# A change to a kernel

A Trainium2 kernel in raw Bass. Each change is traced through the code before it is run; then its result is given, and at the end why.

## The inputs

The reference program's inputs, by name, type and shape:

~~~text
x: float32 [8, 128, 256]
ctx_2048: float32 [8, 128, 256]
L0_ffn_Wg: float32 [704, 256]
L0_ffn_Wu: float32 [704, 256]
L0_ffn_Wd: float32 [256, 704]
L0_ffn_Wr: float32 [8, 256]
L0_ffn_Ag: float32 [8, 16, 256]
L0_ffn_Bg: float32 [8, 704, 16]
L0_ffn_Au: float32 [8, 16, 256]
L0_ffn_Bu: float32 [8, 704, 16]
L0_ffn_Ad: float32 [8, 16, 704]
L0_ffn_Bd: float32 [8, 256, 16]
~~~

## The kernel

This version passes the check below. Parts that the changes do not touch are left out, as marked.

~~~python
from contextlib import ExitStack
import concourse.bass as bass
from concourse import mybir
F32 = mybir.dt.float32
F32R = mybir.dt.float32r
I32 = mybir.dt.int32
U32 = mybir.dt.uint32
ALU = mybir.AluOpType
ACT = mybir.ActivationFunctionType
AX = mybir.AxisListType
B, R, D = 8, 128, 256
H, HD = 8, 16
SCALE = float(HD) ** -0.5
F = 704
E, RANK = 8, 16
LORA = 2.0
EPS = 1e-5
NT = B * R
KD = D // 128
MT = (F + 127) // 128
TAIL = F - (MT - 1) * 128
C = 512
NC = NT // C
TC = C // 128
ORDER = [0, 2, 4, 6, 1, 3, 5, 7]
NQ = 3
NH = 4
LAG = 3
MAXROW = 96
RSQRT_SEED = 0x5F3759DF
RSQRT_STEPS = 12
PIECES = [("wr", KD * E), ("ag", KD * 128), ("au", KD * 128), ("wg", KD * MT * 128), ("wu", KD * (MT - 1) * 128),
          ("bg", MT * 128), ("bu", MT * 128), ("wd", MT * D), ("ad", MT * 128), ("bd", D)]
AT = {}
NW = 0
# ... lines 36 to 38 left out
WPARTS = 8
WP = NW // WPARTS
STACK_Q, STACK_K = (0, 0, 1), (0, 1, 0)
def parts_to(name):
    return -(-(AT[name] + dict(PIECES)[name]) // WP)
def xattn_lora_ffn_kernel(nc, x, ctx_in, ctxT, weights, sel, out):
# ... lines 45 to 48 left out
    scratch = nc.dram_tensor("scratch", [B, 4, R, D], F32, kind="Internal").ap()
    with ExitStack() as ctx:
        def sb(name, shape, dt=F32, to=None):
            return (to or ctx).enter_context(nc.sbuf_tensor(name, shape, dt))
        def sem(name):
            return ctx.enter_context(nc.semaphore(name))
        bank = [ctx.enter_context(nc.psum_tensor(f"bank{i}", [128, 512], F32)) for i in range(8)]
        S_BANK, ST_BANK, MAX_BANK, UZ_BANK = [bank[0], bank[1], bank[7]], bank[2:4], bank[4], bank[5:7]
        GU_BANK, O_BANK, D_BANK = [bank[0:2], bank[2:4]], bank[4:6], bank[6:8]
        LOGIT_BANK = [bank[4], bank[7]]
        Z_BANK = [[bank[0], bank[1]], [bank[3], bank[3]]]
        MASK_BANK = [[bank[4], bank[7], bank[4], bank[7]], [bank[3]] * 4]
# ... lines 61 to 80 left out
        Q = sb("Q", [128, NQ, H, D], F32R, to=att)
        K = sb("K", [128, NQ, H, D], F32R, to=att)
        V = sb("V", [128, 2, 2, H, 32], to=att)
        ones = sb("ones", [128, 2, 32], to=att)
        P = sb("P", [128, H, 2, D], to=att)
# ... lines 86 to 153 left out
        w_lo_done = sem("w_lo_done")
        ln2_stat = sem("ln2_stat")
        ln2_step = sem("ln2_step")
        xn_done = sem("xn_done")
        xT_ready = sem("xT_ready")
# ... lines 159 to 188 left out
        def W(part, name, at_col, n):
            a = AT[name] + at_col
            return (w_hi, w_lo)[part][:, a:a + n]
        PASSES = [(0, 0), (1, 0), (0, 1)]
        STAGES = [(m, kind) for m0 in range(0, MT, 2) for kind in range(3) for m in (m0, m0 + 1)]
        NS = len(STAGES)
        READ, CHOSEN, SELECTED = 2, 12, 18
        def group(b):
            return min(b, 2) if b < 4 else 3
        def repeated(i):
            return sels[:, i, :, :].rearrange("p t (e a) -> p (t e) a", a=1).to_broadcast([128, TC * E, RANK])
        def wide_out(i):
            return wide[:, i, :, :, :].rearrange("p t e r -> p (t e) r")
        def pair(xT, p):
            return xT[:, :, 256 * p:256 * (p + 1)].rearrange("p k (b t) -> p b k t", b=2)
        def turned(p):
            bk = MAX_BANK if p == 0 else bank[7]
            return bk[:, :].rearrange("p (b k t) -> p b k t", b=2, k=KD)
        @block.sync
        def _(sp):
            def load(dst, src, g, done):
                b0, b1 = ((0, 1), (1, 2), (2, 4), (4, B))[g]
                sp.dma_start(dst[:, b0:b1, :], src[:, b0:b1, :]).then_inc(done[g], 16)
            def write_k(b):
                sp.wait_ge(lo_k, b + 1)
                sp.dma_start(scratch[b, 2:4].rearrange("t p m -> p t m"), split[:, b % 2, 2:4, :].bitcast(F32))\
                    .then_inc(wrote_k[b % 2], 16)
            def write_q(b):
                sp.wait_ge(lo_q, b + 1)
                sp.dma_start(scratch[b, 0:2].rearrange("t p m -> p t m"), split[:, b % 2, 0:2, :].bitcast(F32))\
                    .then_inc(wrote_q[b % 2], 16)
            def stacks(b, buf, half0, halves, wrote, loaded):
                n = b % NQ
                if b >= NQ:
                    sp.wait_ge(st_ready, H * (b - NQ + 1))
                elif b == 0:
                    sp.wait_ge(c_zero0k if buf is K else c_zero0q, 1)
                else:
                    sp.wait_ge(c_zero, 2 * b)
                sp.wait_ge(wrote[b % 2], 16 * (b // 2 + 1))
                for i, half in enumerate(halves):
                    sp.dma_start(buf[HD * i:HD * (i + 1), n, :, :].bitcast(F32),
                                 scratch[b, half0 + half].rearrange("(h d) m -> d h m", d=HD)).then_inc(loaded[n], 16)
            def stack_k(b):
                stacks(b, K, 2, STACK_K, wrote_k, k_loaded)
                if 0 < b < NQ:
                    sp.wait_ge(c_sel, 1)
                    sp.dma_start(K[MAXROW:MAXROW + 16, b, :, :].bitcast(F32), K[MAXROW:MAXROW + 16, 0, :, :].bitcast(F32))\
                        .then_inc(s_sel[b], 16)
            def stack_q(b):
                stacks(b, Q, 0, STACK_Q, wrote_q, q_loaded)
            def load_weights(w):
                if w >= 2:
                    sp.wait_ge(w_lo_done, w - 1)
                sp.dma_start(w_raw[:, w % 2, :], weights[:, w * WP:(w + 1) * WP]).then_inc(s_w[w], 16)
# ... lines 244 to 284 left out
        def _(pool):
            def zero(buf, n, done):
                pool.memset(buf[:, n, :, :].bitcast(U32), 0).then_inc(done, 1)
            def low_k(b):
                if b >= 2:
                    pool.wait_ge(wrote_k[b % 2], 16 * (b // 2))
                pool.wait_ge(hi_k, b + 1)
                pool.tensor_tensor(split[:, b % 2, 3, :], c_sb[:, b, :], split[:, b % 2, 2, :].bitcast(F32),
                                   ALU.subtract).then_inc(lo_k, 1)
            def low_q(b):
                if b >= 2:
                    pool.wait_ge(wrote_q[b % 2], 16 * (b // 2))
                pool.wait_ge(hi_q, b + 1)
                pool.tensor_tensor(split[:, b % 2, 1, :], qf[:, b % 2, :], split[:, b % 2, 0, :].bitcast(F32),
                                   ALU.subtract).then_inc(lo_q, 1)
            def values(b):
                r = b % 2
                pool.wait_ge(s_ctxT[min(b // 2, 1)], 16)
                if b == 0:
                    pool.wait_ge(c_vzero, 1)
                if b >= 2:
                    pool.wait_ge(uz_done, 2 * (b - 1))
                src = ct_sb[:, b, :, :].rearrange("p k (g t c) -> p k g t c", t=2, c=HD)
                dst = V[:, r, :, :, :].rearrange("p k (g t) c -> p k g t c", t=2)
                pool.tensor_copy(dst[:, :, :, 0, 0:16], src[:, :, :, 0, :])
                pool.tensor_copy(dst[:, :, :, 1, 16:32], src[:, :, :, 1, :]).then_inc(v_ready, 1)
            def residual(b):
                pool.wait_ge(at_done, b + 1)
                if b == 0:
                    pool.wait_ge(c_sel, 1)
                pool.tensor_tensor(x1[:, b, :], x_sb[:, b, :], at[:, b % 2, :], ALU.add).then_inc(x1_done, 1)
            def low_w(w):
                cols = slice(w * WP, (w + 1) * WP)
                pool.wait_ge(w_hi_done, w + 1)
                pool.tensor_tensor(w_lo[:, cols], w_raw[:, w % 2, :], w_hi[:, cols].bitcast(F32),
                                   ALU.subtract).then_inc(w_lo_done, 1)
            def widen(c):
                pool.wait_ge(r_step, SELECTED * c + SELECTED)
                if c >= 1:
                    pool.wait_ge(mask_ready, 4 * c)
                for i in (2, 3):
                    pool.tensor_scalar(wide_out(i), repeated(i), LORA, None, ALU.mult).then_inc(wide_rest, 1)
            zero(Q, 0, c_zero0q)
            pool.memset(ident[:, :], 0.0).then_inc(c_ident, 1)
# ... lines 329 to 367 left out
        def _(act):
            def high_k(b):
                act.wait_ge(s_ctx[group(b)], 16)
                if b >= 2:
                    act.wait_ge(wrote_k[b % 2], 16 * (b // 2))
                act.activation(split[:, b % 2, 2, :], c_sb[:, b, :], ACT.Copy).then_inc(hi_k, 1)
            def high_q(b):
                if b >= 2:
                    act.wait_ge(wrote_q[b % 2], 16 * (b // 2))
                act.wait_ge(qf_ready, b + 1)
                act.activation(split[:, b % 2, 0, :], qf[:, b % 2, :], ACT.Copy).then_inc(hi_q, 1)
            def high_w(w):
                act.wait_ge(s_w[w], 16)
                act.activation(w_hi[:, w * WP:(w + 1) * WP], w_raw[:, w % 2, :], ACT.Copy).then_inc(w_hi_done, 1)
            def max_rows(b):
                act.wait_ge(mt_ready, b + 1)
                if b >= 2:
                    act.wait_ge(rows_loaded[b % 2], 16 * (b // 2))
                act.activation(mx_rows[:, b % 2, :], MAX_BANK[0:16, 0:D], ACT.Copy).then_inc(mt_copied, 1)
                act.wait_ge(mt_copied, b + 1)
                if b >= NQ:
                    act.wait_ge(st_ready, H * (b - NQ + 1))
                act.dma_start(Q[MAXROW:MAXROW + 16, b % NQ, :, :].bitcast(F32),
                              mx_rows[:, b % 2, :].bitcast(F32).rearrange("p (a m) -> p a m", a=1).to_broadcast([16, H, D]))\
                    .then_inc(rows_loaded[b % 2], 16)
            def exp(b, i):
                n = H * b + i
                act.wait_ge(st_ready, n + 1)
                if n >= H:
                    act.wait_ge(uz_done, n // 4 - 1)
                act.activation(P[:, n % H, :, :], ST_BANK[n % 2][:, :], ACT.Exp, scale=SCALE).then_inc(exp_done, 1)
            def high_x(p):
                act.wait_ge(xT_ready, p + 1)
                act.activation(pair(xT_hi, p), turned(p), ACT.Copy).then_inc(xT_hi_done, 1)
            def copy_logits(c):
                act.wait_ge(lT_ready, c + 1)
                if c >= 1:
                    act.wait_ge(logits_ready, c)
                act.activation(lT[:, :], LOGIT_BANK[c][0:E, :], ACT.Copy).then_inc(lT_copied, 1)
            def copy_z(c, j):
                act.wait_ge(z_ready, 2 * c + j + 1)
                if c >= 1:
                    act.wait_ge(z_masked, 4 * c)
                act.activation(z_raw[:, j, :], Z_BANK[c][j][:, :], ACT.Copy).then_inc(z_copied, 1)
            def exp_logits(c):
                act.wait_ge(r_step, SELECTED * c + READ)
                if c >= 1:
                    act.wait_ge(r_step, SELECTED * c)
                act.activation(pr[:, :, :], lg[:, :, :], ACT.Exp).then_inc(r_exp, 1)
            def high_z(c, k):
                act.wait_ge(z_masked, 4 * c + k + 1)
                act.activation(z_hi[:, c, k // 2, k % 2, :], z[:, k // 2, k % 2, :], ACT.Copy).then_inc(z_hi_done, 1)
            def copy_mask(c, k):
                act.wait_ge(mask_ready, 4 * c + 2 + k + 1)
                act.activation(weight_mask[:, c, k, :], MASK_BANK[c][2 + k][:, :], ACT.Copy).then_inc(mask_copied, 1)
            def gate(n):
                m, kind = STAGES[n % NS]
                p = TAIL if m == MT - 1 else 128
                act.wait_ge(gu_ready, n + 1)
                if n >= 2:
                    act.wait_ge(hid_done, n - 1)
                act.activation(silu[0:p, n % 2, :], GU_BANK[m % 2][0][0:p, :], ACT.Silu).then_inc(silu_done, 1)
            def high_h(n):
                m, kind = STAGES[n % NS]
                p = TAIL if m == MT - 1 else 128
                act.wait_ge(hid_done, n + 1)
                if n >= NH:
                    act.wait_ge(down_done, n - NH + 1)
                act.activation(h_hi[0:p, n % NH, :], hid[0:p, n % 3, :], ACT.Copy).then_inc(h_hi_done, 1)
            def high_a(c, o):
                n = 2 * c + o
                act.wait_ge(low_sum, n + 1)
                if c >= 1:
                    act.wait_ge(o_ready, 2 * c)
                half = slice(o * C // 2, (o + 1) * C // 2)
                act.activation(a_hi[:, half], low[:, 0, half], ACT.Copy).then_inc(a_hi_done, 1)
            high_k(0)
            high_k(1)
            high_q(0)
            act.wait_ge(c_zero0k, 1)
            act.wait_ge(s_sel[0], 16)
            act.activation(K[MAXROW:MAXROW + 16, 0, :, :], sel_sb[MAXROW:MAXROW + 16, :, :], ACT.Copy).then_inc(c_sel, 1)
            high_k(2)
            high_q(1)
            high_q(2)
            high_k(3)
            max_rows(0)
            high_q(3)
            for b in range(B):
                if b == B - 1:
                    high_x(1)
                for i in range(H):
                    exp(b, i)
                    if 1 <= b < B - 1 and i == 7:
                        high_w(b - 1)
                    if b == 0 and i == 3:
                        max_rows(1)
                    if i == 5:
                        if 1 <= b < B - 1:
                            max_rows(b + 1)
                        if b + 4 < B:
                            high_k(b + 4)
                            high_q(b + 4)
                    if b == 6 and i == 1:
                        high_x(0)
                    if b == B - 1 and i == 1:
                        copy_logits(0)
                    if b == B - 1 and i == 3:
                        copy_z(0, 0)
                        high_w(b - 1)
                        exp_logits(0)
                    if b == B - 1 and i == 5:
                        copy_z(0, 1)
            high_z(0, 0)
            high_z(0, 1)
            high_w(WPARTS - 1)
            gate(0)
            copy_mask(0, 0)
            high_z(0, 2)
            high_z(0, 3)
            high_h(0)
            gate(1)
            copy_mask(0, 1)
            for n in range(2, NC * NS):
                for step in (high_h, gate) if n in (NS, NC * NS - 1) else (gate, high_h):
                    step(n - (step is high_h))
                if n in (3, 5):
                    high_x(n // 2 + 1)
                if n == 6:
                    copy_logits(1)
                if n == 8:
                    exp_logits(1)
                if n in (12, 13):
                    copy_z(1, n - 12)
                if n == 15:
                    high_z(1, 0)
                    high_z(1, 1)
                if n == 16:
                    high_z(1, 2)
                    high_z(1, 3)
                if n == 17:
                    copy_mask(1, 0)
                if n == 18:
                    copy_mask(1, 1)
                if n == NS + 1:
                    high_a(0, 0)
                    high_a(0, 1)
            high_h(NC * NS - 1)
            high_a(NC - 1, 0)
            high_a(NC - 1, 1)
        @block.tensor
        def _(pe):
            def scores(b, i):
                n, q, h = H * b + i, b % NQ, ORDER[i]
                if i == 0:
                    pe.wait_ge(k_loaded[q], 16 * len(STACK_K) * (b // NQ + 1))
                    pe.wait_ge(q_loaded[q], 16 * len(STACK_Q) * (b // NQ + 1))
                if n >= 3:
                    pe.wait_ge(max_done, n - 2)
                for mh in range(2):
                    mm = pe.matmul(S_BANK[n % 3][:, mh * D:(mh + 1) * D], Q[0:96, q, h, mh * 128:(mh + 1) * 128],
                                   K[0:96, q, h, :], start=True, stop=True)
                mm.then_inc(s_ready, 1)
            def scoresT(b, i):
                n, q, h = H * b + i, b % NQ, ORDER[i]
                if i == 0:
                    if b < NQ:
                        if b == 0:
                            pe.wait_ge(c_sel, 1)
                        else:
                            pe.wait_ge(s_sel[b], 16)
                    pe.wait_ge(rows_loaded[b % 2], 16 * (b // 2 + 1))
                if n >= 2:
                    pe.wait_ge(exp_done, n - 1)
                rows = MAXROW + 16
                for nh in range(2):
                    mm = pe.matmul(ST_BANK[n % 2][:, nh * D:(nh + 1) * D], K[0:rows, q, h, nh * 128:(nh + 1) * 128],
                                   Q[0:rows, q, h, :], start=True, stop=True)
                mm.then_inc(st_ready, 1)
            def max_rows(b):
                pe.wait_ge(mx_lo, b + 1)
                if b >= 1:
                    pe.wait_ge(mt_copied, b)
                if b == B - 1:
                    pe.wait_ge(xT_hi_done, 1)
                    pe.wait_ge(xT_lo_done, 1)
                for mh in range(2):
                    mm = pe.matmul(MAX_BANK[0:16, mh * 128:(mh + 1) * 128],
                                   mx_split[:, b % 2, mh, :, :].bitcast(F32).rearrange("p a h -> p (a h)"),
                                   ident[:, :], start=True, stop=True)
                mm.then_inc(mt_ready, 1)
            def pv(b, s, halves=(0, 1)):
                if halves[0] == 0:
                    pe.wait_ge(exp_done, H * b + 4 * (s + 1))
                uz = UZ_BANK[b % 2]
                if s == 0 and halves[0] == 0:
                    pe.wait_ge(v_ready, b + 1)
                    if b >= 2:
                        pe.wait_ge(at_done, b - 1)
                for nh in halves:
                    for p in range(4):
                        pe.matmul(uz[32 * p:32 * p + 32, 0:D], V[:, b % 2, nh, 2 * p + s, :], P[:, 4 * s + p, nh, :],
                                  start=(s == 0 and nh == 0), stop=(s == 1 and nh == 1), skip_group_check=True)
                    for p in range(4):
                        mm = pe.matmul(uz[32 * p:32 * p + 32, D:2 * D], ones[:, s, :], P[:, 4 * s + p, nh, :],
                                       start=False, stop=(s == 1 and nh == 1), skip_group_check=True)
                if halves[-1] == 1:
                    mm.then_inc(uz_done, 1)
            def turn_x(p):
                pe.wait_ge(xn_done, 2 * p + 2)
                if p == 0:
                    pe.wait_ge(mt_copied, B - 1)
                if p == 1:
                    pe.wait_ge(max_done, H * B)
                if p == 2:
                    pe.wait_ge(mask_copied, 2)
                if p == 3:
                    pe.wait_ge(xT_hi_done, p)
                    pe.wait_ge(xT_lo_done, p)
                for b in (2 * p, 2 * p + 1):
                    for k in range(KD):
                        mm = pe.transpose(turned(p)[:, b % 2, k, :], xn2[:, b % 4, k * 128:(k + 1) * 128], ident[:, :])
                mm.then_inc(xT_ready, 1)
            pe.wait_ge(c_ident, 2)
            pe.wait_ge(c_ones, 2)
            xT = (xT_hi, xT_lo)
            def logits(c):
                pe.wait_ge(xT_hi_done, 2 * c + 2)
                pe.wait_ge(xT_lo_done, 2 * c + 2)
                if c == 0:
                    pe.wait_ge(w_lo_done, parts_to("wr"))
                    pe.wait_ge(mt_copied, B)
                for i, (wp, xp) in enumerate(PASSES):
                    for k in range(KD):
                        mm = pe.matmul(LOGIT_BANK[c][0:E, :], W(wp, "wr", k * E, E), xT[xp][:, k, c * C:(c + 1) * C],
                                       start=(i == 0 and k == 0), stop=(i == 2 and k == KD - 1))
                mm.then_inc(lT_ready, 1)
            def turn_logits(c):
                pe.wait_ge(lT_copied, c + 1)
                for t in range(TC):
                    mm = pe.matmul(LOGIT_BANK[c][:, t * E:(t + 1) * E], lT[:, t * 128:(t + 1) * 128], ident[0:E, 0:E],
                                   start=True, stop=True)
                mm.then_inc(logits_ready, 1)
            def z_rows(c, j):
                if c == 0:
                    pe.wait_ge(w_lo_done, parts_to("au"))
                    pe.wait_ge(max_done, H * B)
                elif j == 0:
                    pe.wait_ge(hid_done, 12)
                else:
                    pe.wait_ge(z_copied, 2 * c + 1)
                for i, (wp, xp) in enumerate(PASSES):
                    for k in range(KD):
                        mm = pe.matmul(Z_BANK[c][j][:, :], W(wp, ("ag", "au")[j], k * 128, 128),
                                       xT[xp][:, k, c * C:(c + 1) * C], start=(i == 0 and k == 0),
                                       stop=(i == 2 and k == KD - 1))
                mm.then_inc(z_ready, 1)
            def masks(c, i):
                if c == 0:
                    if i == 0:
                        pe.wait_ge(r_step, READ)
                    if i >= 2:
                        pe.wait_ge(z_masked, 2 * (i - 1))
                else:
                    if i == 0:
                        pe.wait_ge(z_copied, 2 * c + 2)
                    if i in (1, 2):
                        pe.wait_ge(z_masked, 4 * c + 2 * i)
                    if i == 3:
                        pe.wait_ge(mask_copied, 2 * c + 1)
                if i < 2:
                    pe.wait_ge(wide_first, 2 * c + i + 1)
                else:
                    pe.wait_ge(wide_rest, 2 * c + i - 1)
                for t in range(TC):
                    mm = pe.transpose(MASK_BANK[c][i][:, t * 128:(t + 1) * 128],
                                      wide[:, i, t, :, :].rearrange("p e r -> p (e r)"), ident[:, :])
                mm.then_inc(mask_ready, 1)
            def stage(c, i):
                m, kind = STAGES[i]
                n = NS * c + i
                g, u = GU_BANK[m % 2]
                if n < 2:
                    if n == 0:
                        pe.wait_ge(z_copied, 2)
                        pe.wait_ge(w_lo_done, parts_to("wu"))
                    else:
                        pe.wait_ge(exp_done, H * B)
                else:
                    pe.wait_ge(hid_done, n - 1)
                if c >= 1 and i == 1:
                    pe.wait_ge(mask_copied, 2 * c + 2)
                if n == 2:
                    pe.wait_ge(w_lo_done, parts_to("bu"))
                if i == 2:
                    pe.wait_ge(z_hi_done, 4 * c + 2)
                    pe.wait_ge(z_lo_done, 4 * c + 2)
                if i == 4:
                    pe.wait_ge(z_hi_done, 4 * c + 4)
                    pe.wait_ge(z_lo_done, 4 * c + 4)
                tail = m == MT - 1
                if kind == 0:
                    for wp, xp in PASSES:
                        for k in range(KD):
                            rhs = xT[xp][:, k, c * C:(c + 1) * C]
                            first = (wp, xp, k) == (0, 0, 0)
                            mm = pe.matmul(g[:, :], W(wp, "wg", (k * MT + m) * 128, 128), rhs,
                                           start=first, stop=False, skip_group_check=True)
                            if not tail:
                                mm = pe.matmul(u[:, :], W(wp, "wu", (k * (MT - 1) + m) * 128, 128), rhs,
                                               start=first, stop=False, skip_group_check=True)
                else:
                    for j, (name, to) in enumerate((("bg", g), ("bu", g if tail else u))):
                        for wp, zp in PASSES:
                            mm = pe.matmul(to[:, :], W(wp, name, m * 128, 128), (z_hi, z_lo)[zp][:, c, kind - 1, j, :],
                                           start=False, stop=(kind == 2), skip_group_check=True)
                mm.then_inc(gu_ready, 1)
            def down(c, i):
                m, kind = STAGES[i]
                n = NS * c + i
                s = n % NH
                pe.wait_ge(h_hi_done, n + 1)
                pe.wait_ge(h_lo_done, n + 1)
                if i == 0:
                    if c == 0:
                        pe.wait_ge(mask_copied, 1)
                        pe.wait_ge(at_done, B)
                        pe.wait_ge(w_lo_done, WPARTS)
                    else:
                        pe.wait_ge(y_done, 2 * c)
                if c == 0 and (m, kind) == (0, 2):
                    pe.wait_ge(r_step, SELECTED + READ)
                if c >= 1 and m == 0 and kind > 0:
                    pe.wait_ge(low_done, 3 * (c - 1) + (1, 3)[kind - 1])
                passes = [(0, h_hi), (1, h_hi)] if m == MT - 1 else [(0, h_hi), (1, h_hi), (0, h_lo)]
                for j, (wp, h) in enumerate(passes):
                    if kind == 0:
                        for t in range(TC):
                            mm = pe.matmul(O_BANK[t // 2][:, (t % 2) * D:(t % 2 + 1) * D],
                                           h[:, s, t * 128:(t + 1) * 128], W(wp, "wd", m * D, D),
                                           start=(m == 0 and j == 0 and t % 2 == 0), stop=False, skip_group_check=True)
                    else:
                        mm = pe.matmul(D_BANK[kind - 1][:, :], W(wp, "ad", m * 128, 128), h[:, s, :],
                                       start=(m == 0 and j == 0), stop=(m == MT - 1 and j == len(passes) - 1))
                mm.then_inc(down_done, 1)
            def lora_out(c, o):
                pe.wait_ge(a_hi_done, 2 * c + o + 1)
                for wp, a in ((0, a_hi), (1, a_hi), (0, a_lo)):
                    if a is a_lo:
                        pe.wait_ge(a_lo_done, 2 * c + o + 1)
                    for t in (2 * o, 2 * o + 1):
                        mm = pe.matmul(O_BANK[o][:, (t % 2) * D:(t % 2 + 1) * D], a[:, t * 128:(t + 1) * 128],
                                       W(wp, "bd", 0, D), start=False, stop=True, skip_group_check=True)
                mm.then_inc(o_ready, 1)
            for i in range(H):
                scores(0, i)
            max_rows(0)
            for i in range(H):
                scores(1, i)
            for i in range(H):
                if i == 5:
                    pv(0, 0, (0,))
                scoresT(0, i)
                if i == 3:
                    max_rows(1)
                if i >= 5:
                    scores(2, i - 5)
            scores(2, 3)
            pv(0, 0, (1,))
            for b in range(1, B - 1):
                scoresT(b, 0)
                scores(b + 1, 4)
                scoresT(b, 1)
                scores(b + 1, 5)
                pv(b - 1, 1, (0,))
                if b == 6:
                    turn_x(0)
                scoresT(b, 2)
                scores(b + 1, 6)
                scoresT(b, 3)
                scores(b + 1, 7)
                pv(b - 1, 1, (1,))
                scoresT(b, 4)
                scoresT(b, 5)
                max_rows(b + 1)
                pv(b, 0, (0,))
                for i in (6, 7):
                    scoresT(b, i)
                    if b + 2 < B:
                        scores(b + 2, i - 6)
                if b + 2 < B:
                    scores(b + 2, 2)
                pv(b, 0, (1,))
                if b + 2 < B:
                    scores(b + 2, 3)
            b = B - 1
            turn_x(1)
            for i in range(H):
                scoresT(b, i)
                if i == 1:
                    pv(b - 1, 1)
                    logits(0)
                if i == 2:
                    turn_logits(0)
                if i == 3:
                    z_rows(0, 0)
                if i == 5:
                    z_rows(0, 1)
                    pv(b, 0, (0,))
                    masks(0, 0)
                    masks(0, 1)
                    pv(b, 0, (1,))
            pv(b, 1)
            for i in range(NS):
                stage(0, i)
                if i == 0:
                    masks(0, 2)
                if i == 1:
                    masks(0, 3)
                if i in (3, 5):
                    turn_x(i // 2 + 1)
                if i == 6:
                    logits(1)
                if i == 7:
                    turn_logits(1)
                if i in (12, 13):
                    z_rows(1, i - 12)
                if i == 14:
                    masks(1, 0)
                if i == 17:
                    masks(1, 2)
                if i >= LAG:
                    down(0, i - LAG)
                if i == 15:
                    masks(1, 1)
            for i in range(NS):
                stage(1, i)
                if i == 0:
                    masks(1, 3)
                    for j in range(NS - LAG, NS):
                        down(0, j)
                if i == 3:
                    lora_out(0, 0)
                    lora_out(0, 1)
                if i == 4:
                    down(1, 0)
                if i >= 4:
                    down(1, i - LAG)
            for i in range(NS - LAG, NS):
                down(1, i)
            lora_out(1, 0)
            lora_out(1, 1)
        @block.vector
        def _(dve):
            def low_x(p):
                dve.wait_ge(xT_hi_done, p + 1)
                dve.tensor_tensor(pair(xT_lo, p), turned(p), pair(xT_hi, p).bitcast(F32), ALU.subtract)\
                    .then_inc(xT_lo_done, 1)
            def rsqrt_steps(which, b0, b1, done, before):
                cols = slice(b0, b1)
                v, t, y = nr_v[:, cols], nr_t[:, cols], rstd[:, which, cols]
                steps = [lambda: dve.tensor_scalar(v, mv[:, which, cols, 1], EPS, None, ALU.add),
                         lambda: dve.tensor_scalar(y.bitcast(U32), v.bitcast(U32), 1, None, ALU.logical_shift_right),
                         lambda: dve.tensor_scalar(y.bitcast(I32), y.bitcast(I32), -1, RSQRT_SEED, ALU.mult, ALU.add)]
                for _ in range(3):
                    steps += [lambda: dve.scalar_tensor_tensor(out=t, in0=y, scalar=-0.5, in1=y, op0=ALU.mult, op1=ALU.mult),
                              lambda: dve.tensor_tensor(t, t, v, ALU.mult),
                              lambda: dve.scalar_tensor_tensor(out=y, in0=t, scalar=1.5, in1=y, op0=ALU.add, op1=ALU.mult)]
                assert len(steps) == RSQRT_STEPS
                for n, step in enumerate(steps):
                    if n:
                        dve.wait_ge(done, before + n)
                    step().then_inc(done, 1)
                    yield
                dve.wait_ge(done, before + RSQRT_STEPS)
                yield
            def go_on(steps, n):
                for _ in range(n):
                    next(steps, None)
            def rsqrt(which, b0, b1, done, before):
                for _ in rsqrt_steps(which, b0, b1, done, before):
                    pass
                return before + RSQRT_STEPS
            def normalise(b):
                if b >= 4:
                    dve.wait_ge(xT_ready, (b - 4) // 2 + 1)
                dve.tensor_scalar(xn2[:, b % 4, :], x1[:, b, :], mv[:, 1, b, 0:1], rstd[:, 1, b:b + 1],
                                  ALU.subtract, ALU.mult).then_inc(xn_done, 1)
            def ln1_stats(b):
                dve.wait_ge(s_x[group(b)], 16)
                dve.bn_stats(stats[:, 0, b, :], x_sb[:, b, :]).then_inc(ln_stat, 1)
                dve.wait_ge(ln_stat, 2 * b + 1)
                dve.bn_aggr(mv[:, 0, b, :], stats[:, 0, b, :]).then_inc(ln_stat, 1)
            def q_full(b):
                if b >= 2:
                    dve.wait_ge(lo_q, b - 1)
                dve.tensor_scalar(qf[:, b % 2, :], x_sb[:, b, :], mv[:, 0, b, 0:1], rstd[:, 0, b:b + 1],
                                  ALU.subtract, ALU.mult).then_inc(qf_ready, 1)
            def maxima(b, i):
                n = H * b + i
                dve.wait_ge(s_ready, n + 1)
                if i == 0 and b >= 2:
                    dve.wait_ge(mx_lo, b - 1)
                dve.tensor_reduce(mx[:, b % 2, :, ORDER[i]], S_BANK[n % 3][:, :].rearrange("p (a n) -> p a n", a=2),
                                  AX.X, ALU.max).then_inc(max_done, 1)
            def max_split(b):
                r = b % 2
                dve.wait_ge(max_done, H * (b + 1))
                if b >= 2:
                    dve.wait_ge(mt_ready, b - 1)
                dve.tensor_copy(mx_split[:, r, :, 0, :], mx[:, r, :, :]).then_inc(mx_hi, 1)
                dve.wait_ge(mx_hi, b + 1)
                dve.tensor_tensor(mx_split[:, r, :, 1, :], mx[:, r, :, :], mx_split[:, r, :, 0, :].bitcast(F32),
                                  ALU.subtract).then_inc(mx_lo, 1)
            def norm(b):
                dve.wait_ge(uz_done, 2 * (b + 1))
                dve.reciprocal(rz[:, :], UZ_BANK[b % 2][:, D:2 * D]).then_inc(rz_done, 1)
                dve.wait_ge(rz_done, b + 1)
                if b >= 2:
                    dve.wait_ge(x1_done, b - 1)
                dve.tensor_tensor(at[:, b % 2, :], UZ_BANK[b % 2][:, 0:D], rz[:, :], ALU.mult).then_inc(at_done, 1)
            def ln2_stats(b):
                dve.wait_ge(x1_done, b + 1)
                dve.bn_stats(stats[:, 1, b, :], x1[:, b, :]).then_inc(ln2_stat, 1)
                dve.wait_ge(ln2_stat, 2 * b + 1)
                dve.bn_aggr(mv[:, 1, b, :], stats[:, 1, b, :]).then_inc(ln2_stat, 1)
            step = [0]
            def done(ins, beside=None):
                step[0] += 1
                ins.then_inc(r_step, 1)
                if beside is not None:
                    go_on(beside, 1)
                dve.wait_ge(r_step, step[0])
            def col(i):
                return mcol[:, i, :].rearrange("p (t a) -> p t a", a=1).to_broadcast([128, TC, E])
            def choose(c, beside=None):
                dve.wait_ge(logits_ready, c + 1)
                if c == 0:
                    dve.wait_ge(c_rev, 1)
                else:
                    dve.wait_ge(wide_rest, 2 * c)
                    dve.wait_ge(r_exp, c)
                lgt = LOGIT_BANK[c][:, 0:TC * E].rearrange("p (t e) -> p t e", e=E)
                done(dve.tensor_reduce(mcol[:, 0, :], lgt, AX.X, ALU.max), beside)
                done(dve.tensor_tensor(lg[:, :, :], lgt, col(0), ALU.subtract), beside)
                assert step[0] == SELECTED * c + READ
                done(dve.scalar_tensor_tensor(out=tmp[:, :, :], in0=lg[:, :, :], scalar=0.0, in1=rev[:, :, :],
                                              op0=ALU.is_ge, op1=ALU.mult), beside)
                done(dve.tensor_reduce(mcol[:, 1, :], tmp[:, :, :], AX.X, ALU.max), beside)
                done(dve.tensor_tensor(sels[:, 0, :, :], rev[:, :, :], col(1), ALU.is_equal), beside)
                done(dve.scalar_tensor_tensor(out=lg2[:, :, :], in0=sels[:, 0, :, :], scalar=-3e38, in1=lg[:, :, :],
                                              op0=ALU.mult, op1=ALU.add), beside)
                done(dve.tensor_reduce(mcol[:, 2, :], lg2[:, :, :], AX.X, ALU.max), beside)
                done(dve.tensor_tensor(tmp[:, :, :], lg2[:, :, :], col(2), ALU.is_ge), beside)
                done(dve.tensor_tensor(tmp[:, :, :], tmp[:, :, :], rev[:, :, :], ALU.mult), beside)
                done(dve.tensor_reduce(mcol[:, 3, :], tmp[:, :, :], AX.X, ALU.max), beside)
                done(dve.tensor_tensor(second[:, :, :], rev[:, :, :], col(3), ALU.is_equal), beside)
                done(dve.tensor_tensor(sels[:, 1, :, :], second[:, :, :], sels[:, 0, :, :], ALU.subtract), beside)
                assert step[0] == SELECTED * c + CHOSEN
                if c >= 1:
                    dve.wait_ge(mask_ready, 4 * c)
                for i in range(2):
                    dve.tensor_scalar(wide_out(i), repeated(i), LORA, None, ALU.mult).then_inc(wide_first, 1)
            def weigh(c):
                dve.wait_ge(r_exp, c + 1)
                done(dve.tensor_reduce(mcol[:, 4, :], pr[:, :, :], AX.X, ALU.add))
                done(dve.reciprocal(mcol[:, 5, :], mcol[:, 4, :]))
                done(dve.tensor_tensor(pr[:, :, :], pr[:, :, :], col(5), ALU.mult))
                done(dve.tensor_tensor(sels[:, 2, :, :], pr[:, :, :], sels[:, 0, :, :], ALU.mult))
                done(dve.tensor_tensor(sels[:, 3, :, :], pr[:, :, :], second[:, :, :], ALU.mult))
                done(dve.tensor_copy(mcol[:, 0, :], mcol[:, 5, :]))
                assert step[0] == SELECTED * (c + 1)
            def mask_z(c, d):
                dve.wait_ge(mask_ready, 4 * c + d + 1)
                dve.wait_ge(z_copied, 2 * c + 2)
                if c >= 1:
                    dve.wait_ge(z_hi_done, 4 * c)
                    dve.wait_ge(z_lo_done, 4 * c)
                for j in range(2):
                    dve.tensor_tensor(z[:, d, j, :], z_raw[:, j, :], MASK_BANK[c][d][:, :], ALU.mult).then_inc(z_masked, 1)
            def low_z(c, d):
                for j in range(2):
                    dve.wait_ge(z_hi_done, 4 * c + 2 * d + j + 1)
                    dve.tensor_tensor(z_lo[:, c, d, j, :], z[:, d, j, :], z_hi[:, c, d, j, :].bitcast(F32),
                                      ALU.subtract).then_inc(z_lo_done, 1)
            def gate(n):
                m, kind = STAGES[n % NS]
                tail = m == MT - 1
                p = TAIL if tail else 128
                dve.wait_ge(silu_done, n + 1)
                if n >= 3:
                    dve.wait_ge(h_hi_done, n - 2)
                    dve.wait_ge(h_lo_done, n - 2)
                up = GU_BANK[m % 2][0][64:128, :] if tail else GU_BANK[m % 2][1][:, :]
                dve.tensor_tensor(hid[0:p, n % 3, :], silu[0:p, n % 2, :], up, ALU.mult).then_inc(hid_done, 1)
            def low_h(n):
                m, kind = STAGES[n % NS]
                tail = m == MT - 1
                p = TAIL if tail else 128
                dve.wait_ge(h_hi_done, n + 1)
                dve.wait_ge(hid_done, n + 1)
                to = h_hi[64:128, n % NH, :] if tail else h_lo[:, n % NH, :]
                dve.tensor_tensor(to, hid[0:p, n % 3, :], h_hi[0:p, n % NH, :].bitcast(F32),
                                  ALU.subtract).then_inc(h_lo_done, 1)
            def down_rows0(c):
                dve.wait_ge(down_done, NS * c + NS - 2)
                dve.wait_ge(mask_copied, 2 * c + 2)
                if c >= 1:
                    dve.wait_ge(a_hi_done, 2 * c)
                dve.tensor_tensor(low[:, 0, :], D_BANK[0][:, :], weight_mask[:, c, 0, :], ALU.mult).then_inc(low_done, 1)
            def down_rows1(c, o):
                dve.wait_ge(down_done, NS * (c + 1))
                half = slice(o * C // 2, (o + 1) * C // 2)
                dve.tensor_tensor(low[:, 1, half], D_BANK[1][:, half], weight_mask[:, c, 1, half], ALU.mult)\
                    .then_inc(low_done, 1)
                dve.wait_ge(low_done, 3 * c + o + 2)
                dve.tensor_tensor(low[:, 0, half], low[:, 0, half], low[:, 1, half], ALU.add).then_inc(low_sum, 1)
            def low_a(c, o):
                half = slice(o * C // 2, (o + 1) * C // 2)
                dve.wait_ge(a_hi_done, 2 * c + o + 1)
                if c >= 1:
                    dve.wait_ge(o_ready, 2 * c)
                dve.tensor_tensor(a_lo[:, half], low[:, 0, half], a_hi[:, half].bitcast(F32), ALU.subtract)\
                    .then_inc(a_lo_done, 1)
            def final(c, o):
                dve.wait_ge(o_ready, 2 * c + o + 1)
                if c >= 1:
                    dve.wait_ge(s_out[o], 16 * c)
                b = TC * c + 2 * o
                dve.tensor_tensor(y_sb[:, o, :], x1[:, b:b + 2, :].rearrange("p b d -> p (b d)"), O_BANK[o][:, :],
                                  ALU.add).then_inc(y_done, 1)
            dve.memset(K[:, 0, :, :].bitcast(U32), 0).then_inc(c_zero0k, 1)
            ln1_stats(0)
            dve.wait_ge(ln_stat, 2)
            at_step = rsqrt(0, 0, 1, ln_step, 0)
            q_full(0)
            for b in range(1, 4):
                ln1_stats(b)
            dve.wait_ge(ln_stat, 8)
            at_step = rsqrt(0, 1, 4, ln_step, at_step)
            q_full(1)
            q_full(2)
            for i in range(H):
                maxima(0, i)
            max_split(0)
            q_full(3)
            for i in range(H):
                maxima(1, i)
            max_split(1)
            for b in range(4, B):
                ln1_stats(b)
            dve.wait_ge(ln_stat, 2 * B)
            rsqrt(0, 4, B, ln_step, at_step)
            q_full(4)
            q_full(5)
            for i in range(3):
                maxima(2, i)
            for b in range(1, B - 1):
                if b == 5:
                    dve.wait_ge(ln2_stat, 8)
                ln2 = rsqrt_steps(1, 0, 4, ln2_step, 0) if b == 5 else iter(())
                for i in range(3, H):
                    maxima(b + 1, i)
                    go_on(ln2, 1)
                    if b == 6 and i == 5:
                        low_x(0)
                max_split(b + 1)
                go_on(ln2, 1)
                norm(b - 1)
                if b == 6:
                    normalise(2)
                    normalise(3)
                go_on(ln2, 1)
                if b + 2 < B:
                    for i in range(3):
                        maxima(b + 2, i)
                        go_on(ln2, 1)
                ln2_stats(b - 1)
                if b + 5 < B:
                    q_full(b + 5)
                if b == 5:
                    go_on(ln2, RSQRT_STEPS)
                    normalise(0)
                    normalise(1)
            low_x(1)
            norm(B - 2)
            ln2_stats(B - 2)
            dve.wait_ge(ln2_stat, 2 * (B - 1))
            ln2 = rsqrt_steps(1, 4, B - 1, ln2_step, RSQRT_STEPS)
            choose(0, ln2)
            go_on(ln2, 1)
            weigh(0)
            for b in range(4, B - 1):
                normalise(b)
            mask_z(0, 0)
            mask_z(0, 1)
            norm(B - 1)
            low_z(0, 0)
            gate(0)
            low_z(0, 1)
            low_h(0)
            gate(1)
            ln2_stats(B - 1)
            dve.wait_ge(ln2_stat, 2 * B)
            rsqrt(1, B - 1, B, ln2_step, 2 * RSQRT_STEPS)
            normalise(B - 1)
            for n in range(2, NC * NS):
                if n in (NS, NC * NS - 1):
                    low_h(n - 1)
                gate(n)
                if n == NS + 3:
                    final(0, 0)
                    final(0, 1)
                if n in (14, 15):
                    mask_z(1, n - 14)
                if n not in (NS, NC * NS - 1):
                    low_h(n - 1)
                if n in (3, 5):
                    low_x(n // 2 + 1)
                if n == 7:
                    choose(1)
                if n == 9:
                    weigh(1)
                if n == NS:
                    down_rows0(0)
                if n in (16, 18):
                    low_z(1, n // 2 - 8)
                if n == NS:
                    down_rows1(0, 0)
                    down_rows1(0, 1)
                if n == NS + 1:
                    low_a(0, 0)
                    low_a(0, 1)
            down_rows0(NC - 1)
            low_h(NC * NS - 1)
            for o in range(2):
                down_rows1(NC - 1, o)
            for o in range(2):
                low_a(NC - 1, o)
            for o in range(2):
                final(NC - 1, o)
_OUTS = [((8, 128, 256), "float32")]
def kernel(**inputs):
    import numpy as _np
    import concourse.bacc as _bacc
    from concourse import mybir as _mybir
    from concourse.bass_utils import run_bass_kernel_spmd as _run
    a = {k: _np.ascontiguousarray(v) for k, v in inputs.items()}
    ctx_in = a["ctx_2048"]
    def tiles(m, width):
        k = m.shape[0] // 128
        o = _np.zeros((128, k, width), m.dtype)
        o[:, :, :m.shape[1]] = m.reshape(k, 128, m.shape[1]).transpose(1, 0, 2)
        return o.reshape(128, k * width)
    full, tail = (MT - 1) * 128, TAIL
    wg, wu = a["L0_ffn_Wg"].T, a["L0_ffn_Wu"].T
    wg_l = _np.concatenate([wg, wu[:, full:]], axis=1)
    wu_l = wu[:, :full]
    ag = a["L0_ffn_Ag"].reshape(E * RANK, D).T
    au = a["L0_ffn_Au"].reshape(E * RANK, D).T
    bg = a["L0_ffn_Bg"].transpose(0, 2, 1).reshape(E * RANK, F)
    bu = a["L0_ffn_Bu"].transpose(0, 2, 1).reshape(E * RANK, F)
    pad = _np.zeros((E * RANK, tail), bg.dtype)
    bg_l = _np.concatenate([bg, pad], axis=1)
    bu_l = _np.concatenate([bu[:, :full], pad, bu[:, full:]], axis=1)
    def twice_tail(m):
        return tiles(_np.concatenate([m, m[full:]], axis=0), m.shape[1])
    wd_l = twice_tail(a["L0_ffn_Wd"].T)
    ad_l = twice_tail(a["L0_ffn_Ad"].reshape(E * RANK, F).T)
    bd_l = a["L0_ffn_Bd"].transpose(0, 2, 1).reshape(E * RANK, D)
    parts = {"wg": tiles(wg_l, MT * 128), "wu": tiles(wu_l, (MT - 1) * 128), "ag": tiles(ag, 128), "au": tiles(au, 128),
             "wr": tiles(a["L0_ffn_Wr"].T, E), "bg": bg_l, "bu": bu_l, "wd": wd_l, "ad": ad_l, "bd": bd_l}
    weights = _np.concatenate([parts[name] for name, _ in PIECES], axis=1)
    sel = _np.zeros((2, H, H, D), _np.float32)
    for h in range(H):
        sel[:, h, h, :] = -1.0
    arrays = {
        "x": a["x"], "ctx_in": ctx_in, "ctxT": _np.ascontiguousarray(ctx_in.transpose(0, 2, 1)),
        "weights": _np.ascontiguousarray(weights), "sel": sel.reshape(2 * H, H, D),
    }
    nc = _bacc.Bacc("TRN2", target_bir_lowering=False, num_devices=1)
    args = [nc.dram_tensor(n, v.shape, _mybir.dt.from_np(v.dtype), kind="ExternalInput").ap() for n, v in arrays.items()]
    for i, (shape, dtype) in enumerate(_OUTS):
        args.append(nc.dram_tensor(f"out_{i}", shape, _mybir.dt.from_np(_np.dtype(dtype)), kind="ExternalOutput").ap())
    xattn_lora_ffn_kernel(nc, *args)
    r = _run(nc, [arrays], core_ids=[0])
    return r.results[0]["out_0"]
~~~

## The check

Each version is built for the chip and then run in the instruction-level simulator with its race detector on. The run must end, and the outputs must be finite and agree with the reference within bounds. A version can fail by a data race, a semaphore race, a deadlock, NaN or inf, wrong values, a read of memory that it has not written, or a refusal by the build. The simulator fills memory that was never written with NaN and refuses most reads of bytes that still belong to an earlier tile.

## Change 1, to the kernel above

~~~diff
--- before.py
+++ after.py
@@ -767,16 +767,16 @@
                 if i == 1:
                     pv(b - 1, 1)
                     logits(0)
-                if i == 2:
+                if i == 3:
                     turn_logits(0)
-                if i == 3:
                     z_rows(0, 0)
                 if i == 5:
                     z_rows(0, 1)
+                if i == 6:
                     pv(b, 0, (0,))
-                    masks(0, 0)
-                    masks(0, 1)
-                    pv(b, 0, (1,))
+            masks(0, 0)
+            masks(0, 1)
+            pv(b, 0, (1,))
             pv(b, 1)
             for i in range(NS):
                 stage(0, i)
@@ -900,7 +900,7 @@
                 dve.wait_ge(r_step, step[0])
             def col(i):
                 return mcol[:, i, :].rearrange("p (t a) -> p t a", a=1).to_broadcast([128, TC, E])
-            def choose(c, beside=None):
+            def read_logits(c, beside=None):
                 dve.wait_ge(logits_ready, c + 1)
                 if c == 0:
                     dve.wait_ge(c_rev, 1)
@@ -911,6 +911,7 @@
                 done(dve.tensor_reduce(mcol[:, 0, :], lgt, AX.X, ALU.max), beside)
                 done(dve.tensor_tensor(lg[:, :, :], lgt, col(0), ALU.subtract), beside)
                 assert step[0] == SELECTED * c + READ
+            def choose(c, beside=None):
                 done(dve.scalar_tensor_tensor(out=tmp[:, :, :], in0=lg[:, :, :], scalar=0.0, in1=rev[:, :, :],
                                               op0=ALU.is_ge, op1=ALU.mult), beside)
                 done(dve.tensor_reduce(mcol[:, 1, :], tmp[:, :, :], AX.X, ALU.max), beside)
@@ -1054,6 +1055,7 @@
             ln2_stats(B - 2)
             dve.wait_ge(ln2_stat, 2 * (B - 1))
             ln2 = rsqrt_steps(1, 4, B - 1, ln2_step, RSQRT_STEPS)
+            read_logits(0, ln2)
             choose(0, ln2)
             go_on(ln2, 1)
             weigh(0)
@@ -1069,8 +1071,7 @@
             gate(1)
             ln2_stats(B - 1)
             dve.wait_ge(ln2_stat, 2 * B)
-            rsqrt(1, B - 1, B, ln2_step, 2 * RSQRT_STEPS)
-            normalise(B - 1)
+            ln2 = rsqrt_steps(1, B - 1, B, ln2_step, 2 * RSQRT_STEPS)
             for n in range(2, NC * NS):
                 if n in (NS, NC * NS - 1):
                     low_h(n - 1)
@@ -1080,13 +1081,20 @@
                     final(0, 1)
                 if n in (14, 15):
                     mask_z(1, n - 14)
+                if n in (2, 3):
+                    go_on(ln2, 4)
                 if n not in (NS, NC * NS - 1):
                     low_h(n - 1)
+                if n == 4:
+                    go_on(ln2, RSQRT_STEPS)
+                    normalise(B - 1)
                 if n in (3, 5):
                     low_x(n // 2 + 1)
                 if n == 7:
+                    read_logits(1)
+                if n == 12:
                     choose(1)
-                if n == 9:
+                if n == 13:
                     weigh(1)
                 if n == NS:
                     down_rows0(0)
~~~

### Trace

1. The diff, hunk by hunk.
 - PE, b = 7 loop: `turn_logits(0)` moves from i = 2 to i = 3 (bank 4). `pv(7,0,(0,))` moves to i = 6 (bank 6). `masks(0,0)`, `masks(0,1)` (banks 4, 7) and `pv(7,0,(1,))` move behind the loop.
 - DVE: `choose` is cut into `read_logits` (two `r_step` increments) and `choose` (ten, plus the `wide_first` pair).
 - DVE, before the gate loop: `read_logits(0, ln2)` is added. The rsqrt for column 7 becomes a generator and `normalise(7)` leaves this place.
 - DVE gate loop: four rsqrt steps at n = 2 and n = 3, the rest and `normalise(7)` at n = 4, `read_logits(1)` at 7, `choose(1)` at 12, `weigh(1)` at 13.

2. Names after the cut. `lgt` is built and used only inside `read_logits`; `choose` starts from `in0=lg[:, :, :]` and `rev`. Both functions take `c`. The counter runs 0 to 2 (assert READ), 2 + 10 = 12 (assert CHOSEN), then six in `weigh` to 18. For c = 1: 18, 20, 30, 36. Every assert holds.

3. Does the first split still finish the rsqrt of columns 4 to 6? `ln2` gets 2 + 10 = 12 advances through `done(..., beside)`, which is RSQRT_STEPS. The remaining `go_on(ln2, 1)` runs the closing `dve.wait_ge(done, before + RSQRT_STEPS)` with before = 12, value 24. Then `normalise(4..6)` reads complete `rstd` columns.

4. Column 7. `before` = 24. Two advances of 4 take `ln2_step` to 32. At n = 4, twelve advances give steps nine to twelve (36), then the closing wait; the leftover `next` calls return None. Each step except the first starts with its own wait, so a gate or `low_h` placed between groups loses no ordering. The first step reads `mv[:, 1, 7, 1]`, and `dve.wait_ge(ln2_stat, 2 * B)` stays before the loop. The intervening instructions never touch `nr_v`, `nr_t` or `rstd`. The Trainium skill says same-engine DVE reads after writes need the semaphore; here it is present.

5. Who consumes `normalise(7)`? `turn_x(3)` waits `xn_done` 8 at PE i = 5, after `stage(0,5)`. DVE at n = 4 first does `gate(4)`, needing `silu_done` 5, hence `stage(0,4)`, which waits `hid_done` 3 and `z_hi_done`/`z_lo_done` 4. Then `low_h(3)` needs ACT `high_h(3)`, issued at ACT n = 4 after `high_x(2)` at n = 3. `high_x(2)` needs `turn_x(2)` at PE i = 3, waiting `xn_done` 6; `normalise(0..6)` gave 7. So DVE reaches `normalise(7)` without `turn_x(3)`. ACT `high_x(3)` at n = 5 and DVE `low_x(3)` at n = 5 both come later. No cycle. The slot is xn2[3]; its wait is `xT_ready` 2, so `turn_x(1)` has finished reading it.

6. PE end of attention: can late masks block an exp? ACT in b = 7: `high_x(1)`, exp 0, 1, `copy_logits(0)`, exp 2, 3, `copy_z(0,0)`, `high_w(6)`, `exp_logits(0)`, exp 4, 5, `copy_z(0,1)`, exp 6, 7, then `high_z(0,0)`.
 - `logits(0)` at i = 1 releases `copy_logits(0)`; `turn_logits(0)` waits `lT_copied` 1, which needs only exp(7,1). `scoresT(7,3)` before it waits `exp_done` 58, which is exp(7,1).
 - `copy_z(0,0)` needs `z_rows(0,0)` at i = 3: `max_done` 64 is given before `low_x(1)`, and `parts_to("au")` is 1 (NW = 7440, WP = 930, end column 528).
 - `exp_logits(0)` waits `r_step` 2; `read_logits(0)` waits `logits_ready` 1 from i = 3. Nothing in it waits for ACT's later work.
 - `scoresT(7,5)` (n = 61) waits `exp_done` 60, exp(7,3), issued before `copy_z(0,0)`. `scoresT(7,6)` waits 61, exp(7,4), which needs `exp_logits(0)` passed. `scoresT(7,7)` waits 62, exp(7,5), issued before `copy_z(0,1)`. `z_rows(0,1)` at i = 5 releases that copy.
 - After the loop masks wait `wide_first` 1 and 2, from `choose(0)`, which waits on no PE work past `turn_logits(0)`. DVE `weigh(0)` needs only `r_exp` 1. Then `mask_z` gets `mask_ready` 1, 2.
 No cycle.

7. P and bank 6. Does the later `pv(7,0,...)` let an exp overwrite slots it reads? P slots 0..3 hold exp 56..59 and no batch follows. `exp(7,4..7)` write slots 4..7 after `uz_done` 14, from `pv(6,1)` at i = 1. `pv(7,0,(0,))` keeps `exp_done` 60, `v_ready` 8 and `at_done` 6. Between the two halves only banks 4 and 7 are written, so the started group in bank 6 keeps its bits. `pv(7,1)` waits `exp_done` 64, increments `uz_done` to 16 for `norm(7)`.

8. Banks 4 and 7 under the masks. `masks(0,0)` overwrites the logits in bank 4; `r_step` 2 says that both DVE reads finished. Bank 7 held `turned(1)`; `logits(0)` had waited `xT_hi_done` 2 and `xT_lo_done` 2. `masks(0,2)` and `masks(0,3)` wait `z_masked` 2 and 4. Closed.

9. Second chunk: bank 7 again. `logits(1)` and `turn_logits(1)` write bank 7 at i = 6, 7. `down(0,4)`, stage (0, 2), writes D_BANK[1] = bank 7 at i = 7 and waits `r_step` 20. `read_logits(1)` at n = 7 delivers 20 exactly, after `gate(7)` and `low_h(6)`, both fed by `stage(0,7)` and earlier. Had this read moved to 12 PE would stall; it did not.

10. `exp_logits(1)` at ACT n = 8 waits `r_step` 20 and 18. It reads `lg` while `choose(1)` later only reads `lg`; `weigh(1)` writes `pr` after `r_exp` 2. `mcol` 0 is consumed inside `read_logits`.

11. Is `choose(1)` at n = 12 in time? `masks(1,0)` at PE i = 14 waits `wide_first` 3 and `z_copied` 4. DVE n = 12 needs `gate(12)` from `stage(0,12)` and `low_h(11)`; both precede i = 14. `mask_z(1,0)` sits at n = 14, behind the new choose and weigh, so no loop. `masks(1,2)` at i = 17 waits `wide_rest` 3, from Pool `widen(1)` on `r_step` 36, given at n = 13. The Pool's issue order is in left-out lines; 36 depends on nothing from Pool beyond `wide_rest` 2, already required by `read_logits(1)`.

12. Buffers rewritten by the delayed `weigh(1)`: `sels` 2 and 3 against `widen(0)`. The `wide_rest` 2 wait moved into `read_logits(1)`, earlier on the same queue, so it still covers them. `wide[0:2]` keeps its `mask_ready` 4 wait inside `choose`. `widen(1)` reads sels 2, 3 after 36, and nothing rewrites them afterwards.

13. Weighing. No buffer, operand or shape is new; each moved read keeps its wait and each wait has a reachable producer. The riskiest move is `normalise(7)` to n = 4 ahead of `turn_x(3)`, closed by `pe.wait_ge(xn_done, 2 * p + 2)` and by DVE reaching it with only stage 4. The forecast is a pass.

Verdict before the run: it passes the check (chance of passing: 93 in 100).

### Result

The version passed the check.

## Why change 1 passed

A near version deadlocked:

~~~text
DeadlockException: Deadlock detected!
simulate(): machine quiescent with 39 timeline(s) still parked — deadlock:
  core 0 I-1854: parked on SemWait { wait: SyncWait { sync_type: semaphore, id: 172, ant_name: Some("r_step"), wait_mode: sem_ge_imm, wait_value: Some(20), wait_reg: None }, receive_overhead_ns: 29 }
  core 0 I-195: parked on SemWait { wait: SyncWait { sync_type: semaphore, id: 194, ant_name: Some("y_done"), wait_mode: sem_ge_imm, wait_value: Some(1), wait_reg: None }, receive_overhead_ns: 0 }
[cut]
~~~

From that version to this one (the hunks that bear on the fault; 3 others are left out):

~~~diff
--- before.py
+++ after.py
@@ -785,9 +785,9 @@
                 if i == 1:
                     masks(0, 3)
-                if i in (3, 6):
-                    turn_x(i // 3 + 1)
+                if i in (3, 5):
+                    turn_x(i // 2 + 1)
+                if i == 6:
+                    logits(1)
                 if i == 7:
-                    logits(1)
-                if i == 8:
                     turn_logits(1)
                 if i in (12, 13):
@@ -901,5 +901,5 @@
             def col(i):
                 return mcol[:, i, :].rearrange("p (t a) -> p t a", a=1).to_broadcast([128, TC, E])
-            def choose(c, beside=None):
+            def read_logits(c, beside=None):
                 dve.wait_ge(logits_ready, c + 1)
                 if c == 0:
@@ -912,4 +912,5 @@
                 done(dve.tensor_tensor(lg[:, :, :], lgt, col(0), ALU.subtract), beside)
                 assert step[0] == SELECTED * c + READ
+            def choose(c, beside=None):
                 done(dve.scalar_tensor_tensor(out=tmp[:, :, :], in0=lg[:, :, :], scalar=0.0, in1=rev[:, :, :],
                                               op0=ALU.is_ge, op1=ALU.mult), beside)
@@ -1077,16 +1082,18 @@
                 if n in (14, 15):
                     mask_z(1, n - 14)
+                if n in (2, 3):
+                    go_on(ln2, 4)
                 if n not in (NS, NC * NS - 1):
                     low_h(n - 1)
                 if n == 4:
-                    ln2_stats(B - 1)
-                    dve.wait_ge(ln2_stat, 2 * B)
-                    rsqrt(1, B - 1, B, ln2_step, 2 * RSQRT_STEPS)
+                    go_on(ln2, RSQRT_STEPS)
                     normalise(B - 1)
-                if n in (3, 6):
-                    low_x(n // 3 + 1)
-                if n == 8:
+                if n in (3, 5):
+                    low_x(n // 2 + 1)
+                if n == 7:
+                    read_logits(1)
+                if n == 12:
                     choose(1)
-                if n == 10:
+                if n == 13:
                     weigh(1)
                 if n == NS:
~~~

The place most easily broken is PE trip i = 7. There `down(0, i - LAG)` is `down(0,4)`, stage (0, 2), and its `pe.wait_ge(r_step, SELECTED + READ)` needs 20. Two placements supply it. `turn_logits(1)` stands at `if i == 7:`, ahead of `down` in the same trip, and gives `logits_ready` 2. `read_logits(1)` stands at `if n == 7:` on DVE, after `gate(7)` and `low_h(6)`, which need nothing later than `stage(0,7)`. The two `done` calls raise `r_step` from 18 to 20. The ten steps of `choose(1)` and its `wide_first` pair stand at n = 12 and `weigh(1)` at n = 13; the first PE consumer of any of them is `masks(1,0)` at i = 14.

The near version had `turn_logits(1)` at i = 8, behind `down(0,4)`, and the whole of `choose(1)` at n = 8, behind `gate(8)`, which needs `stage(0,8)`. Each placement alone closes a cycle with the wait for 20 (each alone: not run). Its message shows I-1854 parked on `r_step` 20. The engine is not named; it is likely PE, since ACT would stop earlier, at its `gate(8)`. I-195 on `y_done` 1 is downstream. The deciding rule comes from the code: each engine's program order plus a semaphore wait whose increment stands behind it.

On a chip. No chip run of this version is shown, and a pass in the simulator leaves that open.

The trace in hindsight. The forecast was right. Step 9 decided it: it found `down(0,4)` waiting for 20, `read_logits(1)` giving exactly 20, and the stall if the read had moved to 12. The near run supports that kind of stall.
Step 7 is false in "Between the two halves only banks 4 and 7 are written": `pv(7,0,(0,))` stands at i = 6, so `scoresT(7,7)` at i = 7 also falls between them and writes `ST_BANK[1]`, bank 3. Bank 6 is still untouched, so the conclusion of step 7 holds.
Step 11 is false in "36 depends on nothing from Pool beyond `wide_rest` 2". DVE at n = 13 stands behind `gate(13)`, hence behind `down(0,0)`, which waits `w_lo_done` 8, and behind `ln2_stats(7)`, which waits `x1_done` 8; both are Pool increments. Neither needs `r_step` 36 by the printed function bodies, but the Pool's issue order is left out, so step 11 rests partly on that. The pass settles this order in the simulator only.

To carry over. When work on one engine is split or delayed across loop trips, find the lowest semaphore value another engine waits for inside it, and check that both the increment and its own producers precede that wait in each engine's order.
